# A change to a kernel

A Trainium2 kernel in raw Bass. Each change is traced through the code before it is run; then its result is given, and at the end why.

## The inputs

From the reference program:

~~~python
kernel_name = 'mk_vit_tower_cls_d2_tok_img1024_r4_52c7d8'
~~~

The reference program's inputs, by name, type and shape:

~~~text
x: float32 [16, 3, 96, 96]
cls_tok: float32 [1, 1, 256]
L0_tok_W_lin: float32 [256, 768]
L0_tok_b_lin: float32 [256]
L0_tok_class_token: float32 [1, 1, 256]
L0_tok_position_embeddings: float32 [1, 37, 256]
L0_attn_Wq: float32 [256, 1024]
L0_attn_Wk: float32 [256, 1024]
L0_attn_Wv: float32 [256, 1024]
L0_attn_Wg: float32 [256, 1024]
L0_attn_Wa: float32 [256, 16]
L0_attn_ba: float32 [16]
L0_attn_Wo: float32 [1024, 256]
L0_attn_gn_w: float32 [1024]
L0_attn_gn_b: float32 [1024]
L0_ffn_w_q: float32 [256, 512]
L0_ffn_w_k: float32 [256, 512]
L0_ffn_w_gate: float32 [256, 64]
L0_ffn_value_experts: float32 [8, 8, 256, 64]
L0_ffn_output_experts: float32 [8, 8, 64, 256]
L1_attn_key: float32 [512, 2, 256]
L1_attn_value: float32 [512, 2, 256]
L1_attn_mag_q: float32 []
L1_attn_dir_q: float32 [256, 256]
L1_attn_A_q: float32 [8, 256]
L1_attn_B_q: float32 [256, 8]
L1_attn_bias_q: float32 [256]
L1_attn_mag_v: float32 []
L1_attn_dir_v: float32 [256, 256]
L1_attn_A_v: float32 [8, 256]
L1_attn_B_v: float32 [256, 8]
L1_attn_bias_v: float32 [256]
L1_attn_k_w: float32 [256, 256]
L1_attn_k_b: float32 [256]
L1_attn_out_w: float32 [256, 256]
L1_attn_out_b: float32 [256]
L1_ffn_choice_w: float32 [8, 256]
L1_ffn_w1: float32 [8, 256, 512]
L1_ffn_w2: float32 [8, 512, 256]
~~~

## The kernel

This version passes the check below. Parts that the changes do not touch are left out, as marked.

~~~python
from contextlib import ExitStack
import numpy as np
import concourse.bass as bass
from concourse import mybir
F32 = mybir.dt.float32
F32R = mybir.dt.float32r
BF16 = mybir.dt.bfloat16
I32 = mybir.dt.int32
ALU = mybir.AluOpType
ACT = mybir.ActivationFunctionType
AXX = mybir.AxisListType.X
B, S, D = 16, 38, 256
T = B * S
HB, HT = B // 2, T // 2
NP = 36
KC = D // 128
FC0 = 6
GMAX = 114
H0, C0 = 16, 8
H1, E0, C1 = 8, 8, 4
H2, HD2 = 16, 16
SG = ((0, 128), (128, 128), (256, 128), (384, 128), (512, 96))
QUADS = T // 32
RUN2 = ((0, 320), (320, 288))
# ... lines 25 to 30 stand in the diff
NACT = 4 * T
EPS = 1e-5
VEC = dict(b_lin=(0, 2), cls=(2, 2), class_tok=(4, 2), bias_q=(6, 2), k_b=(8, 2), out_b=(10, 2),
           gn_w=(12, 8), gn_b=(20, 8), mag_q=(28, 1), mag_v=(29, 1), even=(30, 1), odd=(31, 1))
# ... lines 35 to 41 stand in the diff
           causal2=(1002, 4 * 76), same_pos=(1306, 512), other_image=(1818, 128), select=(1946, 4096))
NCSB = 6042
def psum_order():
    out = []
    add = lambda reader, *name: out.append((name, reader))
    halves = (0, 1)
# ... lines 48 to 56 left out
    for c in range(C0):
        if c < C0:
            if c % 4 == 0:
                for gi in range(6):
                    add("dve", "v0", c // 4, gi)
# ... lines 62 to 90 left out
        for kc in range(KC):
# ... lines 92 to 158 left out
    for g2 in range(3):
# ... lines 160 to 205 left out
def build(nc, io):
    with ExitStack() as ctx:
        def sem(name):
            return ctx.enter_context(nc.semaphore(name))
# ... lines 210 to 216 left out
        w_hi = sb("w_hi", [128, SPLIT, PIECE], F32R)
        w_lo = sb("w_lo", [128, SPLIT, PIECE], F32R)
        act_hl = sb("act_hl", [128, 2, NACT], F32R)
        act_hi, act_lo = act_hl[:, 0], act_hl[:, 1]
# ... lines 221 to 226 left out
        one_col = sb("one_col", [128, 1])
# ... lines 228 to 233 left out
        region_x = sb("region_x", [128, NX])
# ... lines 235 to 237 left out
        def const(name):
            o, n = CST[name]
            return cst[:, o:o + n]
# ... lines 241 to 258 left out
        cut = Cut(small_w)
# ... lines 260 to 264 left out
        cut = Cut(region_x)
# ... lines 266 to 269 left out
        cut = Cut(region_x)
# ... lines 271 to 288 left out
        lora = region_x[0:8, cut.at:cut.at + 4 * D]
        cut(4 * D)
        assert cut.at <= NX
        fro = sb("fro", [128, 16])
        cut = Cut(region_x)
        q1, k1 = ([cut(T) for _ in range(2)] for _ in range(2))
        prob1 = [by_group(cut(1216)) for _ in range(2)]
        onehot_rows = region_x[0:64, cut.at:cut.at + T]
        ohwork = region_x[:, cut.at + T:cut.at + T + 384].rearrange("p (g n) -> p g n", g=6)
# ... lines 298 to 307 left out
        junk = cut(D)
        assert cut.at <= NX
        cut = Cut(region_x)
# ... lines 311 to 313 left out
        v2 = cut(5 * D, "p (g n) -> p g n", g=5)
        prob2 = [cut(320) for _ in range(8)]
        prob2t = [cut(320) for _ in range(8)]
        negmax2, rden2 = cut(80), cut(80)
        assert cut.at <= NX
        cut = Cut(region_x)
# ... lines 320 to 326 stand in the diff
        other_rule = [cut((S // 2) ** 2, "p (a b) -> p a b", a=S // 2) for _ in range(2)]
        cut(S * S - 2 * (S // 2) ** 2)
        ptt = cut(256)
# ... lines 330 to 336 stand in the diff
        res = cut(2 * HT * KC, "p (k n) -> p k n", k=KC)
        settled = [cut((S // 2) ** 2, "p (a b) -> p a b", a=S // 2) for _ in range(2)]
        cut(S * S - 2 * (S // 2) ** 2)
        assert cut.at <= NX
        x_in = above_space[:, 0:KC * E3 * B * CAP].rearrange("p (k e b c) -> p k e b c", k=KC, e=E3, b=B)
        w_mlp = [cut(PIECE) for _ in range(3)] + [raw[:, i, :] for i in range(RAW)]
        assert cut.at <= NX
# ... lines 344 to 363 left out
        act_evac = sem("act_evac")
# ... lines 365 to 411 left out
        o2_odd_done = sem("o2_odd_done")
        pv2_filled = sem("pv2_filled")
        out2_filled = sem("out2_filled")
        out2_added = sem("out2_added")
        prob2t_done = sem("prob2t_done")
# ... lines 417 to 422 stand in the diff
        stored = sem("stored")
        gout_hi_done = sem("gout_hi_done")
        settled_set = sem("settled_set")
        warm_done = sem("warm_done")
        def filled(*name):
            return TILE_NO[name] + 1
        def evacuated(*name):
            return READ_NO[name][1]
        def bank(*name):
            return ring[TILE_NO[name] % RING]
        def last_use(n):
# ... lines 434 to 437 left out
            if kind == "oexp":
                return expert_mms, E0 * i + 4 * name[2] + 4
            last = {"v0": ("v0", i, 5), "qk1": ("k1", i, 1),
                    "val": ("val", E0 * i + 4 * name[-1] + 3, 1)}[kind]
# ... lines 442 to 444 left out
        def part1(parts, i):
            if i < 2:
                return parts[i][0:GMAX, :]
# ... lines 448 to 452 left out
        def _(sp):
# ... lines 454 to 464 left out
            def load_mask(j):
# ... lines 466 to 468 left out
                for par in range(2):
                    row = (2 * c + par) * E0 + e
                    sp.dma_start(chosen[j % MASKS][64 * par:64 * par + 64, :],
                                 onehot_hbm[row:row + 1, :].to_broadcast([64, T])).then_inc(chosen_loaded[j % MASKS], 16)
# ... lines 473 to 510 left out
        def _(pe):
            mm = nc.tensor.matmul
            next_tile = [0]
            def open_tile(*name):
# ... lines 515 to 517 left out
                if n >= RING:
                    before_it, reader = PSUM_TILES[n - RING]
                    if reader == "act":
                        pe.wait_ge(act_evac, evacuated(*before_it))
# ... lines 522 to 531 left out
            def norm(n):
                pe.wait_ge(loaded["cst"], 16)
                for hf in range(2):
# ... lines 535 to 541 left out
                    else:
                        pe.wait_ge(out2_added, 2 * hf + 2)
# ... lines 544 to 713 left out
            for w in range(2):
                for kc in range(KC):
                    p = open_tile("dora", w, kc)
                    mm(p[:, 0:D], lora[:, (2 * w) * D + kc * 128:(2 * w) * D + (kc + 1) * 128],
                       lora[:, (2 * w + 1) * D:(2 * w + 2) * D], start=True, stop=True).then_inc(tiles_filled, 1)
# ... lines 719 to 739 left out
            def score1(c, i):
                pe.wait_ge(act_evac, evacuated("k1", c, 1))
# ... lines 742 to 753 left out
            def through_expert(c, e, halves=(0, 1)):
# ... lines 755 to 758 left out
                for mc in range(KC):
                    at = D * (e % 4) + 128 * mc
# ... lines 761 to 765 left out
            def value(j):
                c, e = j // E0, j % E0
                w = piece("val", c, e // 4)
                for hf in range(2):
                    p = open_tile("val", j, hf)
                    for kc in range(KC):
                        at = 512 * kc + 128 * (e % 4)
# ... lines 773 to 790 left out
            def values_transposed(c):
                pe.wait_ge(dve_evac, evacuated("val", E0 * c + E0 - 1, 1))
# ... lines 793 to 797 left out
            def weighted_values(c):
                pe.wait_ge(dve_evac, evacuated("vt1", c, 1))
                pe.wait_ge(act_evac, evacuated("pt1", c, 2))
# ... lines 801 to 828 left out
            for c in range(-1, C1):
                for e in range(E0):
# ... lines 831 to 852 left out
                    if c == 0 and e == 5:
                        pe.wait_ge(dora_sq, 4)
                        p = open_tile("fro")
                        mm(p[:, 0:4], const("ones"), fro[:, 0:4], start=True, stop=True).then_inc(tiles_filled, 1)
# ... lines 857 to 878 left out
            def scores2(mc, j0):
                pe.wait_ge(act_evac, evacuated("k2", mc, 1))
# ... lines 881 to 926 left out
            for kc in range(KC):
# ... lines 928 to 931 left out
                for hf in range(2):
                    for mc in range(KC):
                        last = mm(four[2 * hf + mc][:, 0:HT].rearrange("p (s b) -> p s b", b=HB),
                                  wout2[:, kc, mc * 128:(mc + 1) * 128],
                                  o2t[:, kc, 0:T].rearrange("p (s b) -> p s b", b=B)[:, :, hf * HB:(hf + 1) * HB],
# ... lines 937 to 943 left out
            for gi in BY_HALF:
                t0, n = GRP[gi]
                pe.wait_ge(normed, 6 + t0 // HT + 1)
                for kc in range(KC):
                    last = mm(p[0:n, gi * E3:(gi + 1) * E3], hn[:, kc, t0:t0 + n], choice3[:, kc, :],
                              start=(kc == 0), stop=(kc == KC - 1))
            last.then_inc(tiles_filled, 1)
            for g2 in range(3):
                p = open_tile("x_tok", g2)
                for i in range(2):
                    t0, r = GRP[2 * g2 + i]
                    for kc in range(KC):
                        last = nc.tensor.transpose(p[0:r, i * D + kc * 128:i * D + (kc + 1) * 128],
                                                   hn[:, kc, t0:t0 + r], ident)
                last.then_inc(tiles_filled, 1)
# ... lines 959 to 965 stand in the diff
            p = open_tile("rank_t")
            for i in range(2):
                mm(p[0:GMAX, i * 128:(i + 1) * 128], pt[:, i * GMAX:(i + 1) * GMAX], ident,
                   start=True, stop=(i == 0))
            mm(p[0:GMAX, 128:256], constb("ident")[0:GMAX, 0:GMAX], constb("other_image")[0:GMAX, :],
# ... lines 971 to 984 stand in the diff
                p = open_tile("scatter_t", hf)
                for g, (t0, r) in enumerate(GRP):
                    for b in range(t0 // S, (t0 + r) // S):
                        if t0 // HT == hf:
                            i = b - HB * hf
                            last = mm(p[0:72, i * S:(i + 1) * S], pickw[0:r, b * 72:(b + 1) * 72],
                                      const("pos_of")[0:r, :], start=True, stop=True)
                last.then_inc(tiles_filled, 1)
            pe.wait_ge(dve_evac, evacuated("gather", 5))
            n = B * CAP
            for e in range(E3 + 1):
                if e < E3:
                    m = 2 * e
                    pe.wait_ge(mlp_loaded[m % 6], 16 * (m // 6 + 1))
                    for f2 in range(2):
                        p = open_tile("hid", e, f2)
                        for i in range(2):
                            for kc in range(KC):
                                at = F3 * kc + 128 * (2 * f2 + i)
                                last = mm(p[:, i * n:(i + 1) * n], w_mlp[m % 6][:, at:at + 128], x_in[:, kc, e],
                                          start=(kc == 0), stop=(kc == KC - 1))
                        last.then_inc(tiles_filled, 1)
                if e >= 1:
                    m = 2 * e - 1
                    pe.wait_ge(mlp_loaded[m % 6], 16 * (m // 6 + 1))
                    pe.wait_ge(act_evac, evacuated("hid", e - 1, 1))
                    p = open_tile("y", e - 1)
                    for mc in range(KC):
                        for f in range(4):
                            at = D * f + 128 * mc
                            last = mm(p[:, mc * n:(mc + 1) * n], w_mlp[m % 6][:, at:at + 128],
                                      hid[(e - 1) % 2][:, f * n:(f + 1) * n], start=(f == 0), stop=(f == 3))
                    last.then_inc(tiles_filled, 1)
            pe.wait_ge(dve_evac, evacuated("y", E3 - 1))
            for b2 in range(8):
                p = open_tile("y_tok", b2)
# ... lines 1021 to 1026 left out
            pe.wait_ge(act_evac, evacuated("scatter_t", 1))
            for hf in range(2):
                pe.wait_ge(act_evac, evacuated("y_tok", 4 * hf + 3))
# ... lines 1030 to 1037 left out
        def _(act):
# ... lines 1039 to 1049 left out
            def norm(n):
                if n != 1:
                    nc.scalar.preload_act_table_set("natural_log_exp_and_others")
                def squares(hf):
# ... lines 1054 to 1060 left out
                    else:
                        act.wait_ge(out2_added, 2 * hf + 2)
# ... lines 1063 to 1085 left out
            def split(n):
# ... lines 1087 to 1091 left out
                A(w_hi[:, n % SPLIT, 0:width], raw[:, n % RAW, 0:width], ACT.Copy).then_inc(hi_done, 1)
            def split_norm(n):
                for hf in range(2):
                    act.wait_ge(normed, 2 * n + hf + 1)
                    A(hn_hi[:, :, hf * HT:(hf + 1) * HT], hn[:, :, hf * HT:(hf + 1) * HT],
                      ACT.Copy).then_inc(hn_hi_done, 1)
# ... lines 1098 to 1131 left out
            for c in range(C0):
                if c < C0:
                    tanh_qk0(c, "q0")
                if 1 <= c <= C0:
                    for hf in range(2):
# ... lines 1137 to 1139 left out
                        A(osb[(c - 1) % 2][:, hf * HT:(hf + 1) * HT], bank("pv0", c - 1, hf)[:, 0:HT],
                          ACT.Copy).then_inc(act_evac, 1)
                    act.wait_ge(act_evac, evacuated("pv0", c - 1, 1))
# ... lines 1143 to 1145 left out
                if c < C0:
                    tanh_qk0(c, "k0")
                    if c == 0:
                        for hf in range(2):
                            act.wait_ge(tiles_filled, filled("cum_t", hf))
                            A(cum_t[0:64, hf * HT:(hf + 1) * HT], bank("cum_t", hf)[0:64, 0:HT],
                              ACT.Copy).then_inc(cum_hi_done, 1)
                        act.wait_ge(dve_evac, evacuated("cum"))
                    for i in range(3):
# ... lines 1155 to 1158 left out
                        for x in range(4):
                            gi, hd = (x, 2 * c + i) if i < 2 else (4 + x % 2, 2 * c + x // 2)
                            last = A(decay[i][0:r, x * r:(x + 1) * r], bank("decay", c, i)[0:r, x * r:(x + 1) * r],
                                     ACT.Exp, bias=cum[0:r, gi, hd:hd + 1])
                        last.then_inc(act_evac, 1)
                for n in SPLITS0[c]:
                    split(n)
                if c < C0:
                    for hf in range(2):
# ... lines 1168 to 1170 left out
                        A(tanh_g[c % 3][:, hf * HT:(hf + 1) * HT], bank("g0", c, hf)[:, 0:HT], ACT.Tanh,
                          scale=0.5).then_inc(act_evac, 1)
                if c >= 2:
# ... lines 1174 to 1178 left out
                    A(act_hi[:, o:o + T], osb[l % 2], ACT.Copy).then_inc(og_hi_done, 1)
# ... lines 1180 to 1187 left out
            for hf in range(2):
                act.wait_ge(last_summed, hf + 1)
                A(gated(l)[:, hf * HT:(hf + 1) * HT], bank("pv0", l, hf)[:, 0:HT], ACT.Copy).then_inc(act_evac, 1)
# ... lines 1191 to 1198 left out
            A(act_hi[:, o:o + T], gated(l - 1), ACT.Copy).then_inc(og_hi_done, 1)
            act.wait_ge(wo_mms, l - 1)
            for hf in range(2):
                act.wait_ge(gn_gated, l + 1 + hf)
                o = T * (l % 2) + hf * HT
                A(act_hi[:, o:o + HT], gated(l)[:, hf * HT:(hf + 1) * HT], ACT.Copy).then_inc(og_hi_done, 1)
# ... lines 1205 to 1210 left out
            last.then_inc(act_evac, 1)
            def project1(c):
                for name, dst in (("q1", q1), ("k1", k1)):
                    for hf in range(2):
                        act.wait_ge(tiles_filled, filled(name, c, hf))
                        A(dst[c % 2][:, hf * HT:(hf + 1) * HT], bank(name, c, hf)[:, 0:HT],
                          ACT.Copy).then_inc(act_evac, 1)
# ... lines 1218 to 1221 left out
            def choose(j):
                for hf in range(2):
                    act.wait_ge(tiles_filled, filled("sel", j, hf))
                    A(chosen[j][:, hf * HT:(hf + 1) * HT], bank("sel", j, hf)[:, 0:HT],
                      ACT.Copy).then_inc(act_evac, 1)
# ... lines 1227 to 1239 left out
            for hf in range(2):
                act.wait_ge(tiles_filled, filled("onehot_t", hf))
                A(onehot_t[0:64, hf * HT:(hf + 1) * HT], bank("onehot_t", hf)[0:64, 0:HT],
                  ACT.Copy).then_inc(onehot_bf_done, 1)
# ... lines 1244 to 1246 left out
            for c in range(-1, C1):
                for e in range(E0):
# ... lines 1249 to 1260 left out
                    if c < C1 - 1 and e == 6:
# ... lines 1262 to 1264 left out
                        for i in range(3):
# ... lines 1266 to 1269 left out
                            A(prob1t[i][0:r, :], bank("pt1", c + 1, i)[0:r, 0:4 * r], ACT.Copy).then_inc(act_evac, 1)
                    for n in SPLITS1[c].get(e, ()):
                        split(n)
                if c < C1 - 1:
                    for hf in range(2):
                        if c >= 0:
                            act.wait_ge(masked, E0 * (c + 1))
                        act.wait_ge(tiles_filled, filled("pv1", c + 1, hf))
                        A(gout_hi[:, hf * HT:(hf + 1) * HT].bitcast(F32R), bank("pv1", c + 1, hf)[:, 0:HT],
                          ACT.Copy).then_inc(gout_hi_done, 1)
# ... lines 1280 to 1283 left out
            def keys2(mc, run):
# ... lines 1285 to 1287 left out
                quads = slice(t0 // 32, (t0 + n) // 32)
                A(kpair[:, mc, quads, 0, :], p, ACT.Identity, bias=kb_even_odd[:, 0, mc:mc + 1],
                  scale=col("even"))
                A(kpair[:, mc, quads, 1, :], p, ACT.Identity, bias=kb_even_odd[:, 1, mc:mc + 1],
                  scale=col("odd")).then_inc(act_evac, 1)
# ... lines 1293 to 1300 left out
            for mc in range(KC):
                for qd in range(4):
# ... lines 1303 to 1306 left out
                        act.wait_ge(tiles_filled, filled("pv2", qd))
                    p = (bank("pv2", qd) if mc else four[qd])[:, 0:64 * n].rearrange("p (g e t) -> p g e t", e=2, t=32)
                    o = o2t[:, mc, :].rearrange("p (g q t) -> p g q t", q=4, t=32)[:, 0:n, qd, :]
                    A(o, p[:, :, 0, :], ACT.Copy, scale=col("even")).then_inc(o2_even_done, 1)
            norm(3)
            act.wait_ge(shifted3, 1)
# ... lines 1313 to 1323 stand in the diff
                A(scatter_t[0:72, hf * HT:(hf + 1) * HT], p[0:72, 0:HT], ACT.Copy).then_inc(act_evac, 1)
            for e in range(E3):
                for f2 in range(2):
                    if e >= 2:
                        act.wait_ge(tiles_filled, filled("y", e - 2))
                    act.wait_ge(tiles_filled, filled("hid", e, f2))
                    n = 2 * B * CAP
                    A(hid[e % 2][:, n * f2:n * f2 + n], bank("hid", e, f2)[:, 0:n], ACT.Silu).then_inc(act_evac, 1)
            for b2 in range(8):
                act.wait_ge(tiles_filled, filled("y_tok", b2))
                p = bank("y_tok", b2)
                A(y_tok[0:72, 2 * b2:2 * b2 + 2, :], p[0:72, :].rearrange("p (b n) -> p b n", b=2),
                  ACT.Copy).then_inc(act_evac, 1)
        @block.vector
        def _(dve):
# ... lines 1339 to 1344 left out
            def norm(n, position_major=False):
                for hf in range(2):
# ... lines 1347 to 1349 left out
                    V.tensor_tensor(hc[:, hf], h[:, :, hf * HT:(hf + 1) * HT],
                                    bank("mean", n, hf)[:, 0:HT].unsqueeze(1).to_broadcast([128, KC, HT]),
                                    ALU.subtract).then_inc(dve_evac, 1)
                    dve.wait_ge(tiles_filled, filled("meansq", n, hf))
                    v = log_var[:, hf]
                    V.tensor_tensor(v, bank("meansq", n, hf)[:, 0:HT], v, ALU.subtract).then_inc(dve_evac, 1)
# ... lines 1356 to 1391 left out
            def split_norm(n):
                for hf in range(2):
                    half = slice(hf * HT, (hf + 1) * HT)
                    dve.wait_ge(hn_hi_done, 2 * n + hf + 1)
                    V.tensor_tensor(hn_lo[:, :, half], hn[:, :, half], hn_hi[:, :, half].bitcast(F32),
                                    ALU.subtract).then_inc(hn_lo_done, 1)
# ... lines 1398 to 1416 left out
            def v_tiles(quad, some=range(6)):
                for gi in some:
                    r = GRP[gi][1]
                    dve.wait_ge(tiles_filled, filled("v0", quad, gi))
                    V.tensor_copy(v0[quad][0:r, gi, :], bank("v0", quad, gi)[0:r, :]).then_inc(dve_evac, 1)
# ... lines 1422 to 1440 left out
            for c in range(C0):
                if c < C0:
                    if c == 4:
                        v_tiles(1)
                    for i in range(4):
# ... lines 1446 to 1448 left out
                        V.scalar_tensor_tensor(dst[:, hf * HT:(hf + 1) * HT], tanh_qk[i], 1.0,
                                               bank(name, c, hf)[:, 0:HT], ALU.add, ALU.mult).then_inc(dve_evac, 1)
                if c == 0:
                    for hf in range(2):
                        dve.wait_ge(cum_hi_done, hf + 1)
                        low = cum_t[32:48, hf * HT:(hf + 1) * HT]
                        V.tensor_tensor(low, bank("cum_t", hf)[32:48, 0:HT], low.bitcast(F32),
                                        ALU.subtract).then_inc(dve_evac, 1)
# ... lines 1457 to 1461 left out
                if c >= 2:
# ... lines 1463 to 1466 left out
                    V.tensor_scalar(gshift[l % 2], p[:, 16:32], half_w[:, 1, l:l + 1], half_b[:, l:l + 1],
                                    ALU.mult, ALU.add).then_inc(dve_evac, 1)
                    dve.wait_ge(dve_evac, evacuated("gn_wide", l))
                    o = osb[l % 2].rearrange("p (b s) -> p b s", s=S)
                    V.tensor_tensor(o, o, gscale[l % 2].unsqueeze(2).to_broadcast([128, B, S]),
                                    ALU.mult).then_inc(gn_scaled, 1)
                if 1 <= c <= C0:
# ... lines 1474 to 1476 left out
                    dve.wait_ge(act_evac, evacuated("pv0", l, 1))
# ... lines 1478 to 1481 left out
                if c < C0:
                    for i in range(4):
                        r = GMAX if i < 2 else 76
                        n = 4 * r if i < 2 else 2 * r
                        dve.wait_ge(act_evac, evacuated("decay", c, min(i, 2)))
# ... lines 1487 to 1489 left out
                        V.scalar_tensor_tensor(part1(att, i), bank("score0", c, i)[0:r, 0:n], 0.25,
                                               part1(decay, i), ALU.mult, ALU.mult).then_inc(dve_evac, 1)
                if c >= 2:
                    l = c - 2
                    dve.wait_ge(gn_shifted, l + 1)
                    if l < C0:
                        dve.wait_ge(act_evac, evacuated("g0", l, 1))
                    V.scalar_tensor_tensor(osb[l % 2], tanh_g[l % 3], 1.0, osb[l % 2], ALU.add,
                                           ALU.mult).then_inc(gn_gated, 1)
                if c >= 1:
                    group_moments(c - 1)
                if c >= 2:
# ... lines 1502 to 1505 left out
                    V.tensor_tensor(act_lo[:, o:o + T], osb[l % 2], act_hi[:, o:o + T].bitcast(F32),
                                    ALU.subtract).then_inc(og_lo_done, 1)
            def group_factors(l):
# ... lines 1509 to 1511 left out
                V.tensor_scalar(gshift[l % 2], p[:, 16:32], half_w[:, 1, l:l + 1], half_b[:, l:l + 1],
                                ALU.mult, ALU.add).then_inc(dve_evac, 1)
                dve.wait_ge(dve_evac, evacuated("gn_wide", l))
            def scaled(l):
                o = gated(l).rearrange("p (b s) -> p b s", s=S)
                V.tensor_tensor(o, o, gscale[l % 2].unsqueeze(2).to_broadcast([128, B, S]),
                                ALU.mult).then_inc(gn_scaled, 1)
# ... lines 1519 to 1523 left out
            def low_part0(l, parts, ready):
# ... lines 1525 to 1527 left out
                V.tensor_tensor(act_lo[:, o + parts.start:o + parts.stop], gated(l)[:, parts],
                                act_hi[:, o + parts.start:o + parts.stop].bitcast(F32), ALU.subtract).then_inc(og_lo_done, 1)
# ... lines 1530 to 1547 left out
            V.scalar_tensor_tensor(gated(l - 1), tanh_g[(l - 1) % 3], 1.0, gated(l - 1), ALU.add,
                                   ALU.mult).then_inc(gn_gated, 1)
            dve.wait_ge(act_evac, evacuated("pv0", l, 1))
# ... lines 1551 to 1555 left out
            dve.wait_ge(act_evac, evacuated("g0", l, 1))
            for hf in range(2):
                half = slice(hf * HT, (hf + 1) * HT)
                V.scalar_tensor_tensor(gated(l)[:, half], tanh_g[l % 3][:, half], 1.0, gated(l)[:, half], ALU.add,
                                       ALU.mult).then_inc(gn_gated, 1)
# ... lines 1561 to 1578 left out
            dve.wait_ge(act_evac, evacuated("gate1"))
# ... lines 1580 to 1593 left out
            def score1(c, i):
# ... lines 1595 to 1601 left out
                V.tensor_tensor(part1(prob1[c % 2], i).rearrange("p (x j) -> p x j", x=n), p3,
                                nm.unsqueeze(2).to_broadcast([r, n, r]), ALU.add).then_inc(dve_evac, 1)
            def weights1(c, i):
# ... lines 1605 to 1611 left out
                V.tensor_tensor(sm, sm, gmax[0:r, g0_:g1_, 2 * c + i % 2], ALU.mult).then_inc(scale1_done, 1)
            def mask_ready(j):
                if j < FROM_PE:
                    dve.wait_ge(act_evac, evacuated("sel", j, 1))
# ... lines 1616 to 1629 left out
            def values_transposed(c):
                for i, (r, a, b) in enumerate(both):
# ... lines 1632 to 1634 left out
                    V.tensor_tensor(vals[0:r, a:b, :].rearrange("p g (h k) -> p g h k", h=2),
                                    bank("vt1", c, i)[0:r, 0:128 * (b - a)].rearrange("p (g h k) -> p g h k", h=2, k=64),
                                    gmax[0:r, a:b, 2 * c:2 * c + 2].unsqueeze(3).to_broadcast([r, b - a, 2, 64]),
                                    ALU.mult).then_inc(dve_evac, 1)
            def low_half(c):
                for hf in range(2):
                    half = slice(hf * HT, (hf + 1) * HT)
                    dve.wait_ge(gout_hi_done, 2 * c + hf + 1)
                    if c:
                        dve.wait_ge(masked, E0 * c)
                    V.tensor_tensor(gout_lo[:, half], bank("pv1", c, hf)[:, 0:HT], gout_hi[:, half],
                                    ALU.subtract).then_inc(dve_evac, 1)
            def mask(c, e):
# ... lines 1648 to 1653 left out
                V.tensor_tensor(act_hl[:, :, o:o + T], gout_hl, chosen[i % MASKS].unsqueeze(1).to_broadcast([128, 2, T]),
                                ALU.mult).then_inc(masked, 1)
            def low_part(n):
# ... lines 1657 to 1660 left out
                V.tensor_tensor(w_lo[:, n % SPLIT, 0:width], raw[:, n % RAW, 0:width],
                                w_hi[:, n % SPLIT, 0:width].bitcast(F32), ALU.subtract).then_inc(lo_done, 1)
# ... lines 1663 to 1715 left out
            def queries2(mc, run):
                t0, n = RUN2[run]
                dve.wait_ge(tiles_filled, filled("q2", mc, run))
                V.tensor_scalar(q2[:, mc, t0:t0 + n], bank("q2", mc, run)[:, 0:n], fro[:, 8:9],
                                col("bias_q", mc), ALU.mult, ALU.add).then_inc(dve_evac, 1)
            def values2(sg):
                r = SG[sg][1]
                dve.wait_ge(tiles_filled, filled("v2", sg))
                V.scalar_tensor_tensor(v2[0:r, sg, :], bank("v2", sg)[0:r, 0:D], fro[0:r, 9:10],
                                       rows[0:r, 16:16 + D], ALU.mult, ALU.add).then_inc(dve_evac, 1)
            def shift2(i):
# ... lines 1727 to 1730 left out
                V.tensor_tensor(prob2[i].rearrange("p (x j) -> p x j", j=32), p3,
                                nm.unsqueeze(2).to_broadcast([128, 10, 32]), ALU.add).then_inc(dve_evac, 1)
# ... lines 1733 to 1764 left out
            for mc in range(KC):
                for qd in range(4):
# ... lines 1767 to 1770 left out
                    last = V.scalar_tensor_tensor(o, p[:, :, 1, :], col("odd"), o, ALU.mult, ALU.add)
                    last.then_inc(*((dve_evac, 1) if mc else (o2_odd_done, 1)))
            for hf in range(2):
                for mc in range(KC):
# ... lines 1775 to 1777 left out
                    V.scalar_tensor_tensor(hh, p[:, 0:HT].rearrange("p (s b) -> p s b", b=HB), col("out_b", mc), hh,
                                           ALU.add, ALU.add).then_inc(out2_added, 1)
# ... lines 1780 to 1782 left out
            for r, a, b in both:
                last = V.tensor_reduce(psum3[0:r, a:b, 0], p[0:r, a * E3:b * E3].rearrange("p (g n) -> p g n", n=E3),
                                       AXX, ALU.max)
            settle(last)
            for r, a, b in both:
                last = V.tensor_tensor(pwork[0:r, a:b, :], p[0:r, a * E3:b * E3].rearrange("p (g n) -> p g n", n=E3),
                                       psum3[0:r, a:b, :].to_broadcast([r, b - a, E3]), ALU.subtract)
# ... lines 1790 to 1794 left out
            for r, a, b in both:
                last = V.reciprocal(psum3[0:r, a:b, :], psum3[0:r, a:b, :])
            settle(last)
            for r, a, b in both:
                last = V.tensor_tensor(probs[0:r, a:b, :], pwork[0:r, a:b, :],
                                       psum3[0:r, a:b, :].to_broadcast([r, b - a, E3]), ALU.mult)
# ... lines 1801 to 1810 stand in the diff
            V.tensor_copy(pt[:, 0:GMAX].rearrange("p (i s) -> p i s", i=3),
                          p[:, 0:S].unsqueeze(1).to_broadcast([128, 3, S])).then_inc(dve_evac, 1)
            dve.wait_ge(dve_evac, evacuated("probs_t"))
            hs = S // 2
            rules = (ALU.is_gt, ALU.is_ge)
            def compared(out, own, others, rule):
                n, m = own.stop - own.start, others.stop - others.start
                return V.tensor_tensor(out, pt[:, others].unsqueeze(1).to_broadcast([128, n, m]),
                                       pt[:, own].unsqueeze(2).to_broadcast([128, n, m]), rule)
            own = [slice(hs * x, hs * x + hs) for x in range(2)]
            for x in range(2):
                compared(above[:, own[x], :], own[x], slice(0, S), rules[x])
# ... lines 1823 to 1827 left out
                last = V.copy_predicated(above[:, own[x], own[x]], settled[x].bitcast(I32), other_rule[x])
            settle(last)
            ranks = pt[:, GMAX:2 * GMAX].rearrange("p (i s) -> p i s", i=3)
            settle(V.tensor_reduce(ranks[:, 0], above, AXX, ALU.add))
            V.tensor_copy(ranks[:, 1:3], ranks[:, 0:1].to_broadcast([128, 2, S])).then_inc(rank_done, 1)
            dve.wait_ge(tiles_filled, filled("rank_t"))
# ... lines 1834 to 1840 stand in the diff
            for g, (t0, r) in enumerate(GRP):
                dve.wait_ge(tiles_filled, filled("gather", g))
                n = r // S * E3 * CAP
                b0, b1 = t0 // S, (t0 + r) // S
                for kc in range(KC):
                    last = V.tensor_copy(x_in[:, kc, :, b0:b1, :].rearrange("p e b c -> p b e c"),
                                         bank("gather", g)[:, kc * n:(kc + 1) * n]
                                         .rearrange("p (b e c) -> p b e c", b=b1 - b0, e=E3))
                last.then_inc(dve_evac, 1)
            for e in range(E3):
                dve.wait_ge(tiles_filled, filled("y", e))
                p = bank("y", e)
                V.tensor_copy(y_t[:, :, :, e, :], p[:, 0:2 * B * CAP].rearrange("p (k b c) -> p k b c", k=KC, b=B)
# ... lines 1854 to 1861 left out
        def _(pool):
            G = nc.gpsimd
            G.memset(one_col[:, :], 1.0).then_inc(consts_set, 1)
            G.memset(la_twice, 0.0).then_inc(la_cleared, 1)
            pool.wait_ge(loaded["cst"], 16)
            G.memset(minus_half[:, :], -0.5)
            G.memset(exponents[:, 0:2], 0.5)
            G.memset(exponents[:, 2:4], -1.0).then_inc(consts_set, 1)
# ... lines 1870 to 1875 left out
            def split(n):
                width = PIECES[n][1]
                pool.wait_ge(hi_done, n + 1)
                G.tensor_tensor(w_lo[:, n % SPLIT, 0:width], raw[:, n % RAW, 0:width],
                                w_hi[:, n % SPLIT, 0:width].bitcast(F32), ALU.subtract).then_inc(lo_done, 1)
# ... lines 1881 to 1884 left out
            def widen(l):
# ... lines 1886 to 1888 left out
                G.tensor_scalar(gwide[0:16, 0], wide, 1.0, None, ALU.mult)
                G.tensor_tensor(gwide[0:16, 1], wide, gmean[0:16, 0:2].unsqueeze(2).to_broadcast([16, 2, 64]),
                                ALU.mult).then_inc(gwide_done, 1)
            for c in range(C0):
                if c >= 2:
# ... lines 1894 to 1896 left out
                    G.tensor_tensor(o, o, gshift[l % 2].unsqueeze(2).to_broadcast([128, B, S]),
# ... lines 1898 to 1900 left out
                if c >= 1:
                    l = c - 1
                    pool.wait_ge(gvar_done, l + 1)
                    settle(G.tensor_tensor(gstd[0:16, :], gvar[0:16, :], minus_half[0:16, :], ALU.pow))
# ... lines 1905 to 1911 left out
            settle(G.tensor_tensor(fro[:, 6:8], fro[:, 4:6], exponents[:, 0:2], ALU.pow))
            settle(G.tensor_scalar(fro[:, 6:8], fro[:, 6:8], 1e-8, None, ALU.add))
            settle(G.tensor_tensor(fro[:, 6:8], fro[:, 6:8], exponents[:, 2:4], ALU.pow))
            mags = vec[:, VEC["mag_q"][0]:VEC["mag_q"][0] + 2]
            G.tensor_tensor(fro[:, 8:10], fro[:, 6:8], mags, ALU.mult).then_inc(dora_done, 1)
            for i in range(8):
                pool.wait_ge(rden2_done, i + 1)
# ... lines 1919 to 1924 stand in the diff
                            ptt[0:GMAX, 0:128].unsqueeze(2).to_broadcast([GMAX, 128, CAP]),
                            ALU.mult).then_inc(pickw_done, 1)
def constants():
    f = np.zeros((128, NCST), np.float32)
    b = np.zeros((128, NCSB), np.float32)
    def put(a, table, name, v):
        o, n = table[name]
        a[:v.shape[0], o:o + n] = v.reshape(v.shape[0], -1)
    i = np.arange(128)
    put(f, CST, "ident", np.eye(128))
    put(f, CST, "mean", np.full((128, 128), 1.0 / D))
    put(f, CST, "ones", np.ones((128, 128)))
    put(f, CST, "gn_head", (i[:, None] // 64 == np.arange(2)[None]) / (64.0 * S))
    put(f, CST, "head_sel", (i[:48, None] % 32 == np.arange(H0)[None]) * 1.0)
    put(f, CST, "neg_upto", -1.0 * ((i[:, None] <= i[None]) & (i[:, None] // S == i[None] // S)))
# ... lines 1940 to 1946 stand in the diff
    put(b, CSB, "ident", np.eye(128))
    for suffix, r in (("", GMAX), ("2", 76)):
        t = np.arange(r)
        seen = (t[:, None] // S == t[None] // S) & (t[:, None] >= t[None])
        put(b, CSB, "causal" + suffix, np.tile(np.where(seen, 0, -1e30), (1, 4)))
    t = np.arange(GMAX)
    at = np.zeros((128, GMAX))
    at[64:64 + S] = np.arange(S)[:, None] == t % S
    at[64 + S:FOLD] = np.arange(3)[:, None] == t // S
    put(b, CSB, "unseen_at", at)
    t = np.concatenate([np.arange(r) for _, r in (GRP[0], GRP[1], GRP[4])])
    unseen = np.zeros((128, len(t)))
    unseen[64:64 + S] = np.where(np.arange(S)[:, None] <= t % S, 0, -1e30)
    unseen[64 + S:FOLD] = np.where(np.arange(3)[:, None] == t // S, 0, -1e30)
    put(b, CSB, "unseen", unseen)
    put(b, CSB, "same_pos", np.tile(np.where(i[:, None] % 32 // B == np.arange(32)[None] // B, 0, -1e30), (1, 16)))
    group_of = np.repeat([g for g, (_, r) in sorted(enumerate(GRP), key=lambda x: x[1][0])],
                         [r // S for _, r in sorted(GRP)])
    within = np.arange(B) - np.array(first)[group_of]
    other = np.arange(GMAX)[:, None] // S != within[None]
    put(b, CSB, "other_image", np.repeat(1024.0 * other, E3, 1))
    sel = np.zeros((H1, E0, E0, C1, 2, 64))
    for e in range(E0):
        for hd in range(H1):
            sel[hd, e, e, hd // 2, hd % 2, :] = 1
    put(b, CSB, "select", sel.reshape(64, -1))
    bits = (b.view(np.uint32) >> 16).astype(np.uint16)
# ... lines 1974 to 1976 left out
def part(g, kind, i, j=0):
    two = slice(128 * i, 128 * i + 128)
# ... lines 1979 to 1990 left out
def lay_out(i):
# ... lines 1992 to 1995 left out
    def put(name, v):
        o, n = VEC[name]
        vec[:, o:o + n] = v
# ... lines 1999 to 2041 left out
~~~

## The check

Each version is built for the chip and then run in the instruction-level simulator with its race detector on. The run must end, and the outputs must be finite and agree with the reference within bounds. A version can fail by a data race, a semaphore race, a deadlock, NaN or inf, wrong values, a read of memory that it has not written, or a refusal by the build. The simulator fills memory that was never written with NaN and refuses most reads of bytes that still belong to an earlier tile.

## Change 1, to the kernel above

~~~diff
--- before.py
+++ after.py
@@ -25,6 +25,8 @@
 E3, F3, CAP = 8, 512, S * 2 // 8
 GRP = ((0, 114), (114, 114), (304, 114), (418, 114), (228, 76), (532, 76))
 BY_HALF = (0, 1, 4, 2, 3, 5)
+FIRST_BLOCK = (0, 0, 2, 2, 1, 3)
+BLOCKS = (1, 2, 1, 2, 1, 1)
 RING = 4
 RAW, SPLIT, PIECE = 3, 5, 1024
 NX = 20500
@@ -35,7 +37,7 @@
 NVEC = 32
 FOLD = 64 + S + 3
 CST = dict(ident=(0, 128), mean=(128, 128), ones=(256, 128), neg_upto=(384, 128), head_sel=(512, H0),
-           gn_head=(528, 2), pos_of=(530, S), image_of=(568, 6 * B), iota=(664, CAP), desc=(673, E0),
+           gn_head=(528, 2), pos_of=(530, S), image_of=(568, 6 * 8), iota=(664, CAP), desc=(673, E0),
            position=(681, S))
 NCST = 719
 CSB = dict(ident=(0, 128), unseen_at=(128, GMAX), unseen=(242, 2 * GMAX + 76), causal=(546, 4 * GMAX),
@@ -320,7 +322,8 @@
         probs = cut(6 * E3, "p (g n) -> p g n", g=6)
         pwork = cut(6 * E3, "p (g n) -> p g n", g=6)
         psum3 = cut(6, "p (g n) -> p g n", g=6)
-        pspread = cut(6 * 128, "p (g n) -> p g n", g=6)
+        pspread = cut(6 * 64, "p (g n) -> p g n", g=6)
+        cut(6 * 64)
         pt = cut(2 * GMAX)
         above_space = region_x[:, cut.at:cut.at + 2 * S * S]
         above = cut(S * S, "p (a b) -> p a b", a=S)
@@ -330,7 +333,9 @@
         pick = cut(B * E3 * CAP)
         pickw = cut(B * E3 * CAP)
         y_tok = cut(B * D, "p (b n) -> p b n", b=B)
-        x_tok = y_tok.rearrange("p b n -> p (b n)")[:, 0:6 * D].rearrange("p (g n) -> p g n", g=6)
+        x_hi, x_lo = (y_tok.rearrange("p b n -> p (b n)")[:, 6 * D * i:6 * D * (i + 1)].bitcast(F32R).rearrange(
+            "p (g n) -> p g n", g=6) for i in range(2))
+        x_tok = region_x[:, cut.at:cut.at + 6 * D].rearrange("p (g n) -> p g n", g=6)
         y_t = cut(KC * B * E3 * CAP, "p (k b e c) -> p k b e c", k=KC, b=B, e=E3)
         scatter_t = cut(T)
         hid = [cut(4 * B * CAP) for _ in range(2)]
@@ -417,6 +422,9 @@
         exp3_done = sem("exp3_done")
         shifted3 = sem("shifted3")
         spread_done = sem("spread_done")
+        x_cleared = sem("x_cleared")
+        x_hi_done = sem("x_hi_done")
+        x_lo_done = sem("x_lo_done")
         rank_done = sem("rank_done")
         pick_done = sem("pick_done")
         pickw_done = sem("pickw_done")
@@ -959,7 +967,10 @@
             p = open_tile("probs_t")
             pe.wait_ge(spread_done, 1)
             for gi, (_, r) in enumerate(GRP):
-                last = mm(p[:, 0:S], pspread[0:r, gi], const("pos_of")[0:r, :], start=(gi == 0), stop=(gi == 5))
+                for x in range(BLOCKS[gi]):
+                    at = 32 * (FIRST_BLOCK[gi] + x)
+                    last = mm(p[at:at + 32, 0:S], pspread[0:r, gi, 32 * x:32 * x + 32], const("pos_of")[0:r, :],
+                              start=(gi in (0, 2) or x == 1), stop=(gi > 3 or gi in (1, 3) and x == 0))
             last.then_inc(tiles_filled, 1)
             keep_busy(23)
             pe.wait_ge(rank_done, 1)
@@ -971,14 +982,15 @@
                start=False, stop=True).then_inc(tiles_filled, 1)
             keep_busy(7)
             pe.wait_ge(pick_done, 1)
-            pe.wait_ge(act_evac, evacuated("x_tok", 2))
+            pe.wait_ge(x_lo_done, 3)
             for g, (t0, r) in enumerate(GRP):
                 p = open_tile("gather", g)
                 n = r // S * E3 * CAP
                 at = t0 // S * E3 * CAP
                 for kc in range(KC):
-                    last = mm(p[:, kc * n:(kc + 1) * n], x_tok[0:r, g, kc * 128:(kc + 1) * 128],
-                              pick[0:r, at:at + n], start=True, stop=True)
+                    for part in (x_hi, x_lo):
+                        last = mm(p[:, kc * n:(kc + 1) * n], part[:, g, kc * 128:(kc + 1) * 128],
+                                  pick[:, at:at + n].bitcast(F32R), start=(part is x_hi), stop=(part is x_lo))
                 last.then_inc(tiles_filled, 1)
             pe.wait_ge(pickw_done, 1)
             for hf in range(2):
@@ -1313,11 +1325,14 @@
             for r, a, b in ((GMAX, 0, 4), (76, 4, 6)):
                 last = A(pwork[0:r, a:b, :], pwork[0:r, a:b, :], ACT.Exp)
             last.then_inc(exp3_done, 1)
+            act.wait_ge(x_cleared, 1)
             for g2 in range(3):
                 r = GRP[2 * g2][1]
+                two = slice(2 * g2, 2 * g2 + 2)
                 act.wait_ge(tiles_filled, filled("x_tok", g2))
-                A(x_tok[0:r, 2 * g2:2 * g2 + 2, :], bank("x_tok", g2)[0:r, :].rearrange("p (g n) -> p g n", g=2),
-                  ACT.Copy).then_inc(act_evac, 1)
+                p = bank("x_tok", g2)[0:r, :].rearrange("p (g n) -> p g n", g=2)
+                A(x_hi[0:r, two, :], p, ACT.Copy).then_inc(x_hi_done, 1)
+                A(x_tok[0:r, two, :], p, ACT.Copy).then_inc(act_evac, 1)
             for hf in range(2):
                 act.wait_ge(tiles_filled, filled("scatter_t", hf))
                 p = bank("scatter_t", hf)
@@ -1801,10 +1816,11 @@
             settle(last)
             image_of = const("image_of").rearrange("p (g b) -> p g b", g=6)
             for r, a, b in both:
-                n = b - a
-                last = V.tensor_tensor(pspread[0:r, a:b].rearrange("p g (b e) -> p g b e", e=E3),
-                                       probs[0:r, a:b, :].unsqueeze(2).to_broadcast([r, n, B, E3]),
-                                       image_of[0:r, a:b].unsqueeze(3).to_broadcast([r, n, B, E3]), ALU.mult)
+                n, images_of = b - a, 8 if a == 0 else 4
+                last = V.tensor_tensor(pspread[0:r, a:b, 0:images_of * E3].rearrange("p g (b e) -> p g b e", e=E3),
+                                       probs[0:r, a:b, :].unsqueeze(2).to_broadcast([r, n, images_of, E3]),
+                                       image_of[0:r, a:b, 0:images_of].unsqueeze(3).to_broadcast([r, n, images_of, E3]),
+                                       ALU.mult)
             last.then_inc(spread_done, 1)
             dve.wait_ge(tiles_filled, filled("probs_t"))
             p = bank("probs_t")
@@ -1834,7 +1850,8 @@
             p = bank("rank_t")
             V.tensor_copy(ptt[0:GMAX, :], p[0:GMAX, 0:256]).then_inc(dve_evac, 1)
             dve.wait_ge(dve_evac, evacuated("rank_t"))
-            V.tensor_tensor(pick[0:GMAX, :].rearrange("p (a c) -> p a c", c=CAP),
+            dve.wait_ge(x_cleared, 1)
+            V.tensor_tensor(pick[0:GMAX, :].bitcast(F32R).rearrange("p (a c) -> p a c", c=CAP),
                             ptt[0:GMAX, 128:256].unsqueeze(2).to_broadcast([GMAX, 128, CAP]),
                             const("iota")[0:GMAX, :].unsqueeze(1).to_broadcast([GMAX, 128, CAP]),
                             ALU.is_equal).then_inc(pick_done, 1)
@@ -1919,6 +1936,19 @@
                 p3 = prob2[i].rearrange("p (x j) -> p x j", j=32)
                 G.tensor_tensor(p3, p3, rden2[:, 10 * i:10 * i + 10].unsqueeze(2).to_broadcast([128, 10, 32]),
                                 ALU.mult).then_inc(prob2_scaled, 1)
+            pool.wait_ge(out2_added, 4)
+            for part in (x_hi, x_lo):
+                G.memset(part[96:128, 0:4, :], 0.0)
+                G.memset(part[64:128, 4:6, :], 0.0)
+            G.memset(pick[96:128, :].bitcast(F32R), 0.0).then_inc(x_cleared, 1)
+            pool.wait_ge(x_cleared, 1)
+            for g2 in range(3):
+                r = GRP[2 * g2][1]
+                two = slice(2 * g2, 2 * g2 + 2)
+                pool.wait_ge(x_hi_done, g2 + 1)
+                pool.wait_ge(act_evac, evacuated("x_tok", g2))
+                G.tensor_tensor(x_lo[0:r, two, :], x_tok[0:r, two, :], x_hi[0:r, two, :].bitcast(F32),
+                                ALU.subtract).then_inc(x_lo_done, 1)
             pool.wait_ge(pick_done, 1)
             G.tensor_tensor(pickw[0:GMAX, :].rearrange("p (a c) -> p a c", c=CAP),
                             pick[0:GMAX, :].rearrange("p (a c) -> p a c", c=CAP),
@@ -1940,7 +1970,7 @@
     t = np.arange(GMAX)
     put(f, CST, "pos_of", t[:, None] % S == np.arange(S)[None])
     first = [t0 // S for t0, _ in GRP]
-    put(f, CST, "image_of", np.stack([t[:, None] // S + b0 == np.arange(B)[None] for b0 in first], 1))
+    put(f, CST, "image_of", np.stack([t[:, None] // S + b0 - 4 * q == np.arange(8)[None] for b0, q in zip(first, FIRST_BLOCK)], 1))
     put(f, CST, "iota", np.tile(np.arange(CAP), (128, 1)))
     put(f, CST, "position", np.tile(np.arange(S), (128, 1)))
     put(f, CST, "desc", np.tile(E0 - np.arange(E0), (128, 1)))
~~~

### Trace

1. The hunks in order.
 - Constants: `FIRST_BLOCK`, `BLOCKS`; `image_of` shrinks to 48 columns at 568.
 - `pspread` becomes 6 x 64 with a filler cut of 384.
 - `x_hi`, `x_lo` are F32R views of `y_tok`; `x_tok` moves over `y_t`.
 - New semaphores: `x_cleared`, `x_hi_done`, `x_lo_done`.
 - PE: `probs_t` becomes matmuls into 32-partition blocks.
 - PE: gather waits on `x_lo_done` instead of `act_evac`, and runs two F32R passes over 128 rows.
 - ACT: waits on `x_cleared`, copies each `x_tok` bank twice.
 - DVE: `pspread` product over 8 or 4 images; a wait on `x_cleared`; `pick` written as F32R.
 - Pool: memsets, then three subtractions.
 - Host: the `image_of` values.

2. Constant table. S = 38 and `GRP` starts give first images 0, 3, 8, 11, 6, 14. `np.stack(..., 1)` of six (114, 8) arrays gives (114, 6, 8), reshaped to 48 columns, which matches `(568, 6 * 8)` and ends at 616, below iota at 664. `rearrange("p (g b) -> p g b", g=6)` gives b = 8. Offsets inside the eight: group 0 has 0-2, group 1 has 3-5, group 2 has 8-8 = 0 to 2, group 3 has 3-5, group 4 has 6-4 = 2 and 3, group 5 has 14-12 = 2 and 3. All lie inside the slice each group reads.

3. `pspread`. Groups 0-3 write 8 x 8 = 64 columns; groups 4 and 5 write 32. Matmul slices are `32 * x:32 * x + 32` with x < BLOCKS, so group 1 reads 0-63, group 3 reads 0-63, the rest 0-31. Are unwritten columns read? Only columns 32-63 of groups 4 and 5 stay unwritten, and `BLOCKS` is 1 there. The rows are 0:r in both writer and reader. Closed.

4. `probs_t` accumulation, run by hand:
 - gi 0: partitions 0-31, start, no stop.
 - gi 1, x 0: 0-31, no start, stop. x 1: 32-63, start, no stop.
 - gi 2: 64-95, start. gi 3, x 0: 64-95, stop. x 1: 96-127, start.
 - gi 4: 32-63, no start, stop. gi 5: 96-127, no start, stop.

 Each quadrant gets one start and one following accumulation. Does the start on 64-95, or on 96-127, wipe the open sum on 32-63? The Trainium skill's PSUM page limits the clear to the bank times the quadrants the matmul writes, and says groups in different quadrants are independent. Partition b*8 + e: image 5 is offset 5, x = 1, column 8, partition 32+8 = 40 = 5*8. Image 14 is offset 2, partition 96+16 = 112 = 14*8. All 128 partitions are written before DVE reads `p[:, 0:S]`. The starts 0, 32, 64, 96 are legal column tiles, and MATMULs finish in order, so the increment on gi 5 covers the rest.

5. Space. `probs` 48, `pwork` 48, `psum3` 6, `pspread` plus filler 768, `pt` 228: 1098. Two S*S blocks bring 3986, `ptt` 4242. `pick` 4242-5394, `pickw` to 6546, `y_tok` to 10642, `y_t` to 12946, `scatter_t` 13554, `hid` 14706, `res` 15922, settled block 17366, three weight pieces 20438, below 20500. The old total was the same. `x_hi` takes 6546-8082, `x_lo` 8082-9618, inside `y_tok`; `x_tok` takes 10642-12178, inside `y_t`.

6. Lifetimes of the overlaid bytes. `y_t` is written by DVE after a "y" tile, which follows all gather matmuls on PE, which follow `x_lo_done` 3, which follows every Pool read of `x_tok`. `y_tok` is written by ACT after a `y_tok` tile, again behind the gather on PE. Both close.

7. Does the early memset hit bytes of the second attention? Pool waits `out2_added` 4, the last increment after the output projection's two halves and two chunks. That projection consumed `o2t`, which consumed `prob2t`, `kpair` and `v2`, and DVE's add followed its tiles. Pool's own `prob2` work lies earlier on its queue. Could norm(3) scratch sit in columns 4242-9618 of `region_x`? The declarations of `hc` and `log_var` are left out; no printed line places them there.

8. Pool memsets. `x_cleared` is incremented only by the last one. The GPSIMD page says each core goes through instructions in order and completion needs all eight, so that increment covers the earlier memsets. The following subtractions overwrite rows 96-113 and 64-75 that a memset wrote; `pool.wait_ge(x_cleared, 1)` stands between. Starts at 96 and 64 with 32 and 64 rows stay inside the memory. The operands are SBUF, so Pool may touch them. Is a zero memset through an F32R view accepted by the builder? The skill does not say; no printed line forbids it, and Pool already writes F32R in `w_lo`.

9. Rows. For groups 0-3, ACT writes `x_hi` rows 0-113 after `x_cleared`; rows 114-127 are zero. For groups 4 and 5, rows 0-75 are data and 76-127 zero. `x_lo` matches with Pool as writer. `pick` rows 0-113 come from DVE after `x_cleared`, 114-127 from the memset. In groups 4 and 5, `pick` rows 76-113 are finite 0 or 1 and meet zeros. No NaN is read.

10. Ordering of the splits. g2 = 0: ACT writes `x_hi`, increments `x_hi_done` to 1, writes `x_tok`, increments `act_evac`. Pool waits for both, then subtracts. g2 = 2: counts 3 and `evacuated("x_tok", 2)`; one `act_evac` per tile remains, so the table holds. The bank is released only after the second, in-order read. PE's `x_lo_done` 3 carries `x_hi` and `x_tok` with it, so the removed wait is covered.

11. Gather values. For groups 0-3, kc 0 does `x_hi` with start and `x_lo` with stop in columns 0-215; kc 1 in 216-431, within 512. The second start clears bits, not the finished data. hi + lo restores `x_tok`, and `pick` is 0 or 1, so precision holds. `pickw` still reads rows 0-113 as F32 after `pick_done`.

12. Can a cycle form? Pool waits `out2_added`, produced by DVE before norm(3). ACT's `x_cleared` wait needs only that. DVE's `x_cleared` wait likewise. Pool's later `pick_done` needs DVE, which needs `rank_t`, opened on PE before the `x_lo_done` wait; Pool's subtractions need only ACT and the `x_tok` tiles, earlier on PE. Every wait has an earlier source.

13. Weighing: no fault follows from the printed lines. The riskiest new access is the 128-row gather read of `x_hi`, `x_lo` and `pick`, closed by the memsets under `x_cleared` and `pe.wait_ge(x_lo_done, 3)`. Residual doubt rests on F32R memsets and unseen scratch placement. The forecast is a pass.

Verdict before the run: it passes the check (chance of passing: 77 in 100).

### Result

The version was refused by the build.

~~~text
AssertionError: memset: ap has dtype dt.float32r, which MEMSET cannot write (the compiler back end fails NEFF generation with NCC_IXCG864, an ISA check); memset a float32 bitcast of the access pattern instead, ap.bitcast(dt.float32), which fills it with the constant's float32 bits (a float32r matmul truncates the low 12 mantissa bits of whatever the tile holds)
  line 2069, in kernel: build(nc, io)
  line 1878, in build: @block.gpsimd
  line 1941, in _: G.memset(part[96:128, 0:4, :], 0.0)
~~~

## Trying a fix

The message says MEMSET cannot write dtype float32r; its trace ends at line 1941, `G.memset(part[96:128, 0:4, :], 0.0)`. The change gives `x_hi` and `x_lo` their type with `.bitcast(F32R)` on `y_tok`, so `part` carries it into the instruction. Step 8 asked about this and wrongly let it through: the F32R writes to `w_lo` come from `G.tensor_tensor`, not from a memset. The build stops at the first such line, but `part[64:128, 4:6, :]` and `pick[96:128, :].bitcast(F32R)` have the same slip. The repair can clear the same bytes through float32 views: a bitcast for the two `part` slices, and plain `pick`, which `cut` takes from the F32 `region_x`. Zero has the same bits in both types, so the F32R views that the matmuls need can stay as declared.

~~~diff
--- before.py
+++ after.py
@@ -1939,7 +1939,7 @@
             pool.wait_ge(out2_added, 4)
             for part in (x_hi, x_lo):
-                G.memset(part[96:128, 0:4, :], 0.0)
-                G.memset(part[64:128, 4:6, :], 0.0)
-            G.memset(pick[96:128, :].bitcast(F32R), 0.0).then_inc(x_cleared, 1)
+                G.memset(part[96:128, 0:4, :].bitcast(F32), 0.0)
+                G.memset(part[64:128, 4:6, :].bitcast(F32), 0.0)
+            G.memset(pick[96:128, :], 0.0).then_inc(x_cleared, 1)
             pool.wait_ge(x_cleared, 1)
             for g2 in range(3):
~~~

All five memset instructions of the new Pool block now write float32, so the refused type is gone from each. Bytes, partition ranges, counts and the `x_cleared` increment stay as they were, and no space total moves. What remains is what the refusal hid: a type rule on matmul operands partly filled as float32, or early clears meeting scratch whose placement is left out. The clears are zeros and the traced waits close the printed accesses, so a pass is likely. Chance of passing: 82 in 100.

The patched version was refused by the build.

~~~text
DOES NOT COMPILE: [INTERNAL_ERROR] [NCC_INLA001] Unhandled exception with message: === BIR verification failed ===
Reason: Instruction output is consumed by FP32r matmult I-3211 but is not rounded to FP32r
Instruction: I-52
Opcode: DMACopy
Instruction Source: (DMACopy: I-52)Source Kernel "kernel:"File "kernel.py",line 465
Output index: 0
Argument AP:
Access Pattern: [[20500,128],[1,576]]
Offset: 3648
Memory Location: {region_x}@SB<0,127840>(128x82000)#Internal DebugInfo: <region_x||[128, 20500]>
[cut]
~~~

### A second try, on top of the first

The run shows the first fault gone: the builder passes, and a fault it hid appears in the back end. An output read by float32r matmul I-3211 is not rounded: `DMACopy` I-52, kernel line 465, on `region_x`. Its AP covers columns 3648 to 4223. `pick` starts at 4242 and `x_hi` at 6546, so no bytes overlap; the check likely goes by the whole location. The new gather puts float32r operands into `region_x`, which plain float32 writers share. The operands can go into a tensor declared F32R. `w_hi` has 5 * 1024 = 5120 columns; 1536 + 1536 + 1152 = 4224 fit, and its matmuls precede `out2_added` 4 on PE. A float32 memset there might be unrounded as well, so one Pool subtraction with F32R output clears rows 64 to 127.

~~~diff
--- before.py
+++ after.py
@@ -331,8 +331,10 @@
         cut(S * S - 2 * (S // 2) ** 2)
         ptt = cut(256)
-        pick = cut(B * E3 * CAP)
+        cut(B * E3 * CAP)
+        split_space = w_hi[:, :, :].rearrange("p s n -> p (s n)")
+        pick = split_space[:, 12 * D:12 * D + B * E3 * CAP].bitcast(F32)
         pickw = cut(B * E3 * CAP)
         y_tok = cut(B * D, "p (b n) -> p b n", b=B)
-        x_hi, x_lo = (y_tok.rearrange("p b n -> p (b n)")[:, 6 * D * i:6 * D * (i + 1)].bitcast(F32R).rearrange(
+        x_hi, x_lo = (split_space[:, 6 * D * i:6 * D * (i + 1)].rearrange(
             "p (g n) -> p g n", g=6) for i in range(2))
         x_tok = region_x[:, cut.at:cut.at + 6 * D].rearrange("p (g n) -> p g n", g=6)
@@ -1938,8 +1940,7 @@
                                 ALU.mult).then_inc(prob2_scaled, 1)
             pool.wait_ge(out2_added, 4)
-            for part in (x_hi, x_lo):
-                G.memset(part[96:128, 0:4, :].bitcast(F32), 0.0)
-                G.memset(part[64:128, 4:6, :].bitcast(F32), 0.0)
-            G.memset(pick[96:128, :], 0.0).then_inc(x_cleared, 1)
+            cleared = 12 * D + B * E3 * CAP
+            one = const("ones")[64:128, 0:1].to_broadcast([64, cleared])
+            G.tensor_tensor(split_space[64:128, 0:cleared], one, one, ALU.subtract).then_inc(x_cleared, 1)
             pool.wait_ge(x_cleared, 1)
             for g2 in range(3):
~~~

The printed writers of the moved operands now all write F32R into `w_hi`, as its weight splits do, and no matmul of the gather reads `region_x`. Pool already waits for `cst`, so the ones are loaded. The wider clear is overwritten only after `x_cleared`, and no tensor is added. Risk lies in left-out late uses or aliases of `w_hi`, in the long zero-step operands, and in further back-end rules. A pass is somewhat more likely than not. Chance of passing: 77 in 100.

The patched version passed the check.

The run confirms that MEMSET is gone from `x_hi`, `x_lo` and `pick`, and that the operands in `w_hi` are accepted; it was not run on a chip. The patch cures both faults and keeps the split gather. It gives up `pick`'s old slot, now a bare filler `cut`, and clears more rows than needed. That the check goes by location was a guess, and so was that `w_hi` is idle by then, since the lines that would show its last matmuls are left out. "so the F32R views that the matmuls need can stay as declared" was false: their place in `region_x` had to change. Whether float32 memsets would pass in `w_hi` is untested.

## Why change 1 failed

Two rules decide the case. The first comes from the builder's message: a memset may write float32 bits but not dtype `float32r`. The second comes from the back end, and the first try uncovered it: for a write like the `DMACopy` that its message names, what a float32r matmul consumes must be rounded to that type. The overlap of bytes does not explain the second refusal, because the named DMA writes none of the gather's operands. That the back end judges the whole memory location is an inference that fits both runs.

Before the change the gather multiplied `x_tok` and `pick` as plain float32, so `region_x` could hold DMA results and ordinary scratch beside them. The printed buffers `w_hi`, `w_lo` and `act_hl` are declared F32R as tensors of their own, and the printed writers give them F32R outputs by copies, subtractions and multiplications. A `.bitcast(F32R)` on a slice of `region_x` changes the view, not the tensor that the slice shares with those other writers.

On a chip. The build refuses this version, so no program exists and nothing reaches a chip.

The trace in hindsight. Step 8 asked the right question, "Is a zero memset through an F32R view accepted by the builder?", and closed it with "no printed line forbids it, and Pool already writes F32R in `w_lo`". That line is a `G.tensor_tensor`, so the legality of a dtype was carried from one opcode to another. Step 13 named the doubt but ranked it as residual.

Steps 5 and 6 checked the space and lifetimes of the overlaid bytes and hold for them. No step asked whether float32r operands may live in a tensor that a plain DMA and float32 instructions also write. The first try kept that placement and met the second refusal; the patched version moves the operands to `w_hi`.

To carry over. When a change puts a memset on a tile or view of dtype F32R, check that MEMSET itself may write that dtype; an F32R output of `tensor_tensor` or of an activation does not show it. When it makes matmul operands F32R by a bitcast, check also what else writes the tensor they lie in, and prefer one that is declared and written as F32R throughout.
